# A change to a kernel

A Trainium2 kernel in raw Bass. Each change is traced through the code before it is run; then its result is given, and at the end why.

## The inputs

From the reference program:

~~~python
kernel_name = 'mk_seq_postln_d2_jaxref_r4_e9c903'
~~~

The reference program's inputs, by name, type and shape:

~~~text
L0_attn_x: float32 [8, 512, 256]
L0_attn_Wqkv: float32 [256, 768]
L0_attn_Wproj: float32 [256, 256]
L0_attn_bproj: float32 [256]
L0_attn_alpha: float32 [16]
L0_attn_beta: float32 [16]
L0_attn_gamma: float32 [16]
L0_attn_A: float32 [4, 32, 32]
L0_attn_Wphi1: float32 [4, 32, 16]
L0_attn_bphi1: float32 [4, 16]
L0_attn_Wphi2: float32 [4, 16, 4]
L0_attn_bphi2: float32 [4, 4]
L0_attn_Wpsi1: float32 [4, 32, 32]
L0_attn_bpsi1: float32 [4, 32]
L0_attn_ln_g: float32 [4, 32]
L0_attn_ln_b: float32 [4, 32]
L0_attn_Wpsi2: float32 [4, 32, 4]
L0_attn_bpsi2: float32 [4, 4]
L0_attn_mixing: float32 [4]
L0_attn_temp_scale: float32 []
L0_ffn_slot_query: float32 [1, 16, 256]
L0_ffn_d_Wq: float32 [256, 256]
L0_ffn_d_Wk: float32 [256, 256]
L0_ffn_d_Wv: float32 [256, 256]
L0_ffn_d_Wo: float32 [256, 256]
L0_ffn_d_bq: float32 [256]
L0_ffn_d_bk: float32 [256]
L0_ffn_d_bv: float32 [256]
L0_ffn_d_bo: float32 [256]
L0_ffn_c_Wq: float32 [256, 256]
L0_ffn_c_Wk: float32 [256, 256]
L0_ffn_c_Wv: float32 [256, 256]
L0_ffn_c_Wo: float32 [256, 256]
L0_ffn_c_bq: float32 [256]
L0_ffn_c_bk: float32 [256]
L0_ffn_c_bv: float32 [256]
L0_ffn_c_bo: float32 [256]
L0_ffn_e_ln_g: float32 [16, 256]
L0_ffn_e_ln_b: float32 [16, 256]
L0_ffn_e_W1: float32 [16, 256, 1024]
L0_ffn_e_b1: float32 [16, 1024]
L0_ffn_e_Wg: float32 [16, 256, 1024]
L0_ffn_e_bg: float32 [16, 1024]
L0_ffn_e_W2: float32 [16, 1024, 256]
L0_ffn_e_b2: float32 [16, 256]
L1_attn_Wq: float32 [256, 256]
L1_attn_Wk: float32 [256, 256]
L1_attn_Wv: float32 [256, 256]
L1_attn_Wo: float32 [256, 256]
L1_attn_gn_weight: float32 [256]
L1_attn_gn_bias: float32 [256]
L1_ffn_wqkv: float32 [2, 256, 1536]
L1_ffn_q_scale: float32 [2, 64]
L1_ffn_k_scale: float32 [2, 64]
L1_ffn_wo: float32 [2, 512, 256]
L1_ffn_ln_g: float32 [2, 256]
L1_ffn_ln_b: float32 [2, 256]
L1_ffn_w1: float32 [2, 256, 1364]
L1_ffn_b1: float32 [2, 1364]
L1_ffn_w2: float32 [2, 682, 256]
L1_ffn_b2: float32 [2, 256]
~~~

## The kernel

This version passes the check below. Parts that the changes do not touch are left out, as marked.

~~~python
import concourse.bass as bass
from concourse import mybir
from contextlib import ExitStack
F32 = mybir.dt.float32
BF16 = mybir.dt.bfloat16
ACT = mybir.ActivationFunctionType
ALU = mybir.AluOpType
AX = mybir.AxisListType
P = 128
SEQS, TOKENS, CH = 8, 512, 256
TILES = TOKENS // P
CHUNKS = CH // P
EPS = 1e-5
def split(ap, *sizes):
    names = "abcd"[:len(sizes)]
    return ap.rearrange(f"p ({' '.join(names)}) -> p {' '.join(names)}", **dict(zip(names, sizes)))
# ... lines 17 to 20 left out
def repeated(ap, count):
    return ap.unsqueeze(1).to_broadcast([ap.shape[0], count] + list(ap.shape[1:]))
# ... lines 23 to 25 left out
    def wait_ge(self, sem, value):
        if isinstance(sem, str):
            value += self.continues.get(sem, ("", 0))[1] if value else 0
            sem = self.s[sem]
        if value > self.seen.get(id(sem), 0):
            self.seen[id(sem)] = value
            self.e.wait_ge(sem, value)
class Chain:
    def __init__(self, sem):
        self.sem, self.n = sem, 0
    def up(self):
        self.n += 1
        return self.sem
class Ring:
    def __init__(self, banks, uses, counts):
        self.banks, self.place, self.uses, self.counts = banks, {u: n for n, u in enumerate(uses)}, uses, counts
    def bank(self, use):
        return self.banks[self.place[use] % len(self.banks)]
# ... lines 44 to 53 left out
    def take(self, n):
        at = self.at
        self.at += -(-n // 16) * 16
        assert self.at <= self.end, (self.at, self.end)
        return self.arena[:, at:at + n]
# ... lines 59 to 94 left out
MISC = ("qk", "v", "shift", "gate", "slot", "proj", "turn0", "turn1")
class Block1:
# ... lines 97 to 100 left out
    def layout1(self):
# ... lines 102 to 123 left out
        self.few, self.dens = r.take(64), r.take(4 * TOKENS)
# ... lines 125 to 138 left out
        uses = [x for x in EARLY1 if x[0] in MISC]
# ... lines 140 to 156 left out
        before = None
# ... lines 158 to 191 left out
        ex, v, bank = self.ex[k % 3], self.values[b % 2], self.psum[:, 5 + u % 2]
# ... lines 193 to 203 left out
        bank = self.psum[:, 7]
# ... lines 205 to 260 left out
        s, S = self.s, self.S
# ... lines 262 to 316 left out
        s, S, bank = self.s, self.S, self.psum[:, 7]
# ... lines 318 to 364 left out
        s, S = self.s, self.S
        own = self.own1 = Chain(s["a_dve"])
# ... lines 367 to 374 left out
        before = None
# ... lines 376 to 397 left out
        s, S, own = self.s, self.S, self.own1
# ... lines 399 to 420 left out
        s, own, g = self.s, self.own1, n % 4
# ... lines 422 to 434 left out
        s, own, bank = self.s, self.own1, self.psum[:, 7]
# ... lines 436 to 452 left out
            e.tensor_tensor(x, x, bank[:, 0:CH], ALU.add).then_inc(s["a_x"], 1)
# ... lines 454 to 460 left out
            e.tensor_copy(self.xT[:, unit, 0, 1:], bank).then_inc(s["a_xTd"], 1)
# ... lines 462 to 474 left out
            e.tensor_copy(self.const, bank[:, 0:2]).then_inc(s["s_con"], 1)
# ... lines 476 to 489 left out
        s, S, own, gated = self.s, self.S, self.own1, self.s["a_gated"]
# ... lines 491 to 522 left out
        own = self.ownp1 = Chain(s["a_pool"])
# ... lines 524 to 546 left out
    def gpsimd1_task(self, e, w, kind, unit, index):
        s, own = self.s, self.ownp1
        if kind == "qk" and unit >= 2:
            self.cut1(e, w, own, s["a_cutp"], unit, index)
        elif kind == "v" and index == 0:
            w.wait_ge("n%d" % unit, 16)
            w.wait_ge("l_small", 16)
            e.tensor_tensor(self.x_nat[:, unit], self.x_nat[:, unit], repeated(self.S("a_bproj"), TILES), ALU.add).then_inc(s["a_bias"], 1)
        elif kind == "gather":
# ... lines 556 to 563 left out
            e.dma_start(self.few, self.dens_dram[unit, 0].rearrange("j t -> (j t)").rearrange("(p n) -> p n", p=P)).then_inc(s["a_den_l"], 16)
        elif kind == "inverse":
            w.wait_ge("a_inv", unit + 1)
            e.dma_start(self.dens_dram[unit, 1].rearrange("j t -> (j t)").rearrange("(p n) -> p n", p=P), self.few).then_inc(s["a_inv_s"], 16)
# ... lines 568 to 570 left out
        elif kind == "norm":
            w.wait_ge("a_stat", unit + 1)
# ... lines 573 to 607 left out
    def load1(self, e, kind, *sequences):
        xT = split(self.dram["xT"], SEQS, CHUNKS, TOKENS)
        for b in sequences:
            if kind == "x":
                e.dma_start(self.xT[:, b, :, 1:], xT[:, b]).then_inc(self.s["x%d" % b], 16)
            else:
                e.dma_start(self.x_nat[:, b], self.dram["x"][b].rearrange("(t p) c -> p t c", p=P)).then_inc(self.s["n%d" % b], 16)
    def fetch1(self, e, w, u):
        s, (half, g2) = self.s, divmod(u, 2)
        w.wait_ge("a_st0", 48 * (half + 1))
        w.wait_ge("a_st1", 48 * (half + 1))
        if u >= 4:
            w.wait_ge("a_exp", 16 * (u - 3))
        for side in range(2):
            e.dma_start(split(self.stack[u % 4].bitcast(BF16), 2, UNIT * TOKENS)[0:STACK, side],
                        self.stacks_dram[half, side, :, g2 * UNIT * TOKENS:(g2 + 1) * UNIT * TOKENS]).then_inc(s["a_fetch%d" % (u % 4)], 16)
# ... lines 624 to 647 left out
class Block2:
# ... lines 649 to 687 left out
    def tensor2_slot(self, e, w, n):
        s, ps, a, b, c = self.s, self.psum, n, n - 1, n - 2
        if n == 0:
            w.wait_ge("a_m", 512)
            w.wait_ge("s_met", 1)
            w.wait_ge("s_con", 1)
        for t in range(2):
            if a < SEQS:
                w.wait_ge("a_xTa", a + 1)
                w.wait_ge("a_xTd", a + 1)
                if a:
                    w.wait_ge("s_add", 2 * (a - 1) + t + 1)
# ... lines 700 to 702 left out
            if 0 <= b < SEQS:
                w.wait_ge("s_norm", 2 * b + t + 1)
                if b:
                    w.wait_ge("s_aT", 2 * (b - 1) + t + 1)
                else:
                    w.wait_ge("a_e", 512)
# ... lines 709 to 859 left out
    def bank2(self, w, kind, unit):
        uses = self.uses2
        place = uses.index((kind, unit))
        if place >= 2:
            kind, unit = uses[place - 2]
            w.wait_ge(*{"vo": ("c_cp", unit + 1), "pT0": ("c_aT", 2 * unit + 1), "pT1": ("c_aT", 2 * unit + 2), "turn0": ("c_xT0", unit + 1), "turn1": ("c_xT1", unit + 1)}[kind])
        return self.psum[:, 4 + place % 2]
    @property
    def uses2(self):
        uses = []
# ... lines 870 to 872 left out
    def scalar2_slot(self, e, w, n):
        s, ps, a, b = self.s, self.psum, n, n - 1
        for t in range(2):
            if a < SEQS:
                work = split(self.work2[a % 2][:, 0:1024], 2, TOKENS)
                st = self.work2[a % 2][:, 1024:]
                w.wait_ge("s_neg", 2 * a + t + 1)
                e.activation(work[:, t], work[:, t], ACT.Exp, bias=st[:, t:t + 1], accum_out=st[:, 4 + t:5 + t]).then_inc(s["s_exp"], 1)
            if 0 <= b < SEQS:
# ... lines 882 to 884 left out
                e.activation(self.aT2[b % 2][:, :, t], split(ps[:, 2 + t], TILES, P), ACT.Copy).then_inc(s["s_aT"], 1)
    def scalar2_queries(self, e, w, units):
        for unit in units:
            b, f = QUERIES[unit]
            w.wait_ge("q_mm", unit + 1)
            e.activation(self.query(b)[:, f], self.psum[:, 7], ACT.Identity, bias=self.S("c_bq")[:, f:f + 1]).then_inc(self.s["q_x"], 1)
    def scalar2(self, e, w):
# ... lines 892 to 894 left out
        for q in range(4):
# ... lines 896 to 902 left out
            for n in range(2):
# ... lines 904 to 906 left out
                e.activation(hidT[:, 4 * n:4 * n + 4], split(ps[:, 4 + n], 4, P), ACT.Copy).then_inc(s["x_hidT"], 1)
            self.scalar2_queries(e, w, self.queries_in(q, 2))
            self.scalar2_queries(e, w, self.queries_in(q, 3))
        for n in range(SEQS + 4):
            a, c, d, f = n, n - 2, n - 4, n - 3
            if 0 <= c < SEQS:
                if c >= 2:
                    w.wait_ge("c_av", 2 * (c - 1))
                for pair in range(2):
                    w.wait_ge("c_turn", 2 * c + pair + 1)
                    e.activation(self.p2[c % 2][:, 2 * pair:2 * pair + 2].rearrange("p a b c -> p (a b c)"), ps[:, self.place2("pT%d" % pair, c)], ACT.Copy).then_inc(s["c_aT"], 1)
            if a < SEQS:
# ... lines 919 to 921 left out
                e.activation(self.vo[a % 3].rearrange("p a b -> p (a b)"), ps[:, self.place2("vo", a)], ACT.Copy).then_inc(s["c_cp"], 1)
# ... lines 923 to 934 left out
            if 0 <= d < SEQS:
                for k in range(CHUNKS):
                    w.wait_ge("c_put%d" % k, d + 1)
                    e.activation(self.xT[:, d, k, 1:], ps[:, self.place2("turn%d" % k, d)], ACT.Copy).then_inc(s["c_xT%d" % k], 1)
# ... lines 939 to 942 left out
    def vector2_slot(self, e, w, n):
# ... lines 944 to 947 left out
        if a < SEQS:
            work = split(self.work2[a % 2][:, 0:1024], 2, TOKENS)
            st = self.work2[a % 2][:, 1024:]
            for t in range(2):
# ... lines 952 to 954 left out
                e.tensor_scalar(work[:, t], ps[:, t], self.const[:, t:t + 1], None, ALU.add).then_inc(s["s_add"], 1)
                w.wait_ge("s_add", 2 * a + t + 1)
                e.tensor_reduce(st[:, t:t + 1], work[:, t], AX.X, ALU.max, negate=True).then_inc(s["s_neg"], 1)
# ... lines 958 to 963 left out
        if a < SEQS:
            own = self.own1
            for t in range(2):
                w.wait_ge("s_exp", 2 * a + t + 1)
                e.reciprocal(st[:, 8 + t:9 + t], st[:, 4 + t:5 + t]).then_inc(own.up(), 1)
                w.wait_ge(own.sem, own.n)
                e.tensor_scalar(work[:, t], work[:, t], st[:, 8 + t:9 + t], None, ALU.mult).then_inc(s["s_norm"], 1)
    def vector2(self, e, w):
        s, S, ps, own = self.s, self.S, self.psum, self.own1
        o, h, tmp, st = self.o2, self.h2, self.tmp2, self.st2
# ... lines 974 to 983 left out
        e.bn_stats(st[:, 0:6], o).then_inc(own.up(), 1)
        w.wait_ge(own.sem, own.n)
        e.bn_aggr(st[:, 6:8], st[:, 0:6]).then_inc(s["h_p"], 1)
# ... lines 987 to 989 left out
        e.tensor_scalar(h, o, st[:, 6:7], st[:, 8:9], ALU.subtract, ALU.mult).then_inc(own.up(), 1)
# ... lines 991 to 1017 left out
        for n, (bias, scale) in enumerate((("c_bk", 0.25), ("c_bv", 1.0))):
# ... lines 1019 to 1027 left out
        for n in range(SEQS + 2):
# ... lines 1029 to 1035 left out
            if a < SEQS:
# ... lines 1037 to 1043 left out
                e.tensor_tensor(x.rearrange("p (g r s) -> p r g s", r=4, s=SLOTS2), scores, spread(split(mx, 4, 16), [P, 4, 16, SLOTS2]), ALU.subtract).then_inc(s["c_sub"], 1)
            if 0 <= c < SEQS:
# ... lines 1046 to 1052 left out
                self.stats_of(e, w, "c_x", [2 * c + 1, 2 * c + 1, 2 * c + 2, 2 * c + 2], self.norm2[c % 2], self.x_nat[:, c], s["c_stat"])
        self.vector3_slot(e, w, 0)
    def gpsimd2_slot(self, e, w, n):
        c = n - 2
        if c >= 0:
            w.wait_ge("s_take", c + 1)
            e.tensor_tensor(self.x_nat[:, c], self.x_nat[:, c], repeated(self.S("c_bo"), TILES), ALU.add).then_inc(self.s["s_bias"], 1)
    def gpsimd2(self, e, w):
        s, st, own = self.s, self.st2, self.ownp1
        e.memset(self.padded, 0.0).then_inc(s["h_zero"], 1)
        w.wait_ge("h_p", 1)
        e.tensor_scalar(st[:, 9:10], st[:, 7:8], EPS, None, ALU.add).then_inc(s["h_p"], 1)
        w.wait_ge("h_p", 2)
        e.tensor_tensor(st[:, 8:9], st[:, 9:10], self.half[:, 0:1], ALU.pow).then_inc(s["h_p"], 1)
        for b in range(SEQS):
            self.gpsimd2_values(e, w, b)
        for n in range(SEQS + 2):
# ... lines 1070 to 1073 left out
            if n >= 1 and n - 1 < SEQS:
# ... lines 1075 to 1079 left out
                self.rsqrt(e, w, small, own.sem)
# ... lines 1081 to 1083 left out
    def gpsimd2_values(self, e, w, b):
        w.wait_ge("k_kv", 2)
        for f in range(CHUNKS):
            vb = split(self.kvT[:, 1, f], SEQS, SLOTS2)[:, b]
            i = e.tensor_tensor(split(self.vblk[b][:, f], 8, SLOTS2), repeated(vb, 8), spread(self.S("head_at"), [P, 8, SLOTS2]), ALU.mult)
        i.then_inc(self.s["c_vb"], 1)
    def sync2(self, e, w):
# ... lines 1091 to 1100 left out
        w.wait_ge("a_xTd", SEQS)
# ... lines 1102 to 1105 left out
        for n, name in enumerate(("e_b1", "e_bg")):
# ... lines 1107 to 1117 left out
H3, HD3 = 8, 32
SLOTS3 = SEQS + 3
class Block3:
    SEMS = ["l_r", "l_decay"]
    CONTINUES = {
# ... lines 1123 to 1129 stand in the diff
        ring = Columns(self.arena, self.ring2_at, self.R + 22336)
        self.wq3, self.wkv3, self.wo3 = split(ring.take(512), CHUNKS, CH), split(ring.take(1024), CHUNKS, 2 * CH), split(ring.take(512), CHUNKS, CH)
        self.decay3 = [split(ring.take(1024), CHUNKS, TOKENS) for _ in range(2)]
        low = Columns(self.arena, self.R, self.R + 8224)
        self.a3 = [split(low.take(4 * TOKENS), 4, TOKENS) for _ in range(2)]
        self.qk3 = [split(r.take(2048), 2, CHUNKS, TOKENS) for r in (ring, low)]
        nat = [r.take(2048) for r in (ring, low)]
        self.kn3, self.vn3 = ([split(n[:, at:at + 1024], TILES, CH) for n in nat] for at in (0, 1024))
# ... lines 1138 to 1170 stand in the diff
        if b is not None:
            self.tensor3_y(e, w, b, 0)
            self.tensor3_own(e, w, b, 1)
        if a is not None:
            self.tensor3_values(e, w, a, 0)
# ... lines 1176 to 1190 stand in the diff
            w.wait_ge(*emptied)
        return self.psum[:, self.ring3.bank((kind, unit, index))]
    def tensor3_project(self, e, w, kind, b, g):
        w.wait_ge("c_xT0", b + 1)
        w.wait_ge("c_xT1", b + 1)
        bank = self.bank3(w, kind, b, g)
        weights = self.wq3 if kind == "q" else self.wkv3
        for c in range(CHUNKS):
            i = e.matmul(bank, weights[:, c, g * P:(g + 1) * P], self.xT[:, b, c, 1:], start=c == 0, stop=c == 1)
        i.then_inc(self.s["r_pq"], 1)
    def tensor3_values(self, e, w, b, pair):
        bank = self.bank3(w, "nat", b, pair)
        for n in range(2):
            for c in range(CHUNKS):
                at = 1 + (2 * pair + n) * P
                i = e.matmul(bank[:, n * CH:(n + 1) * CH], self.xT[:, b, c, at:at + P], self.wkv3[:, c, CH:], start=c == 0, stop=c == 1)
# ... lines 1207 to 1213 stand in the diff
    def tensor3_state(self, e, w, b, g):
# ... lines 1215 to 1221 stand in the diff
    def tensor3_own(self, e, w, b, g):
        qk = self.qk3[b % 2]
        w.wait_ge("r_qk", 4 * b + 4)
        if b == 0 and g == 0:
            w.wait_ge("c_sub", SEQS)
# ... lines 1227 to 1234 stand in the diff
                r = slice(32 * j, 32 * j + 32)
                i = e.matmul(self.psum[:, 2 + j, cols], qk[r, 1, g, cols], qk[r, 0, g, cols], start=True, stop=True)
        i.then_inc(self.s["r_own"], 1)
    def tensor3_y(self, e, w, b, g):
        qk, vn, a, s3, bank = self.qk3[b % 2], self.vn3[b % 2], self.a3[g], self.state3[g], self.psum[:, 6 + g]
        if b:
            w.wait_ge("r_yn", 2 * (b - 1) + g + 1)
# ... lines 1242 to 1245 left out
        w.wait_ge("r_a", 8 * b + 4 * g + 4)
        for t in range(1, TILES):
            cols = slice(t * P, (t + 1) * P)
            e.matmul(bank[:, cols], s3[:, t - 1], qk[:, 0, g, cols], start=t == 1, stop=False, skip_group_check=True)
        for t in range(TILES):
            cols = slice(t * P, (t + 1) * P)
            for j in range(4):
# ... lines 1253 to 1266 stand in the diff
                i = e.matmul(bank[:, t * CH:(t + 1) * CH], yn[:, g, n * P:(n + 1) * P], self.wo3[:, g], start=g == 0, stop=g == 1)
        i.then_inc(self.s["r_wo"], 1)
    def tensor3_turn(self, e, w, b):
        w.wait_ge("r_norm", b + 1)
        for c in range(CHUNKS):
            bank = self.bank3(w, "turn%d" % c, b, 0)
            for t in range(TILES):
                i = e.transpose(bank[:, t * P:(t + 1) * P], self.x_nat[:, b, t, c * P:(c + 1) * P], self.ident)
            i.then_inc(self.s["r_put%d" % c], 1)
    def scalar3(self, e, w):
# ... lines 1277 to 1312 stand in the diff
        if b is not None:
# ... lines 1314 to 1331 stand in the diff
        w.wait_ge("l_decay", 32)
        if b >= 2:
            w.wait_ge("r_y", 2 * (b - 1))
        e.tensor_tensor(self.qk3[b % 2][:, side, g], self.psum[:, self.ring3.bank((kind, b, g))], self.decay3[side][:, g], ALU.mult).then_inc(self.s["r_qk"], 1)
    def vector3_state(self, e, w, b, g):
# ... lines 1337 to 1343 stand in the diff
            w.wait_ge("r_y", 2 * (b - 1) + g + 1)
# ... lines 1345 to 1401 stand in the diff
        e.dma_start(self.wq3, split(d["r_WqT"], CHUNKS, CH)).then_inc(self.s["l_r"], 16)
        e.dma_start(self.wkv3, split(d["r_WkvT"], CHUNKS, 2 * CH)).then_inc(self.s["l_r"], 16)
        e.dma_start(self.wo3, split(d["r_WoT"], CHUNKS, CH)).then_inc(self.s["l_r"], 16)
        for n, name in enumerate(("decay_q", "decay_k")):
# ... lines 1406 to 1430 left out
class Block4:
    SEMS = ["m_shifted", "l_wqk4", "l_wv4", "l_wo4", "l_w1", "l_w2", "l_rot", "t_qa", "t_rn", "m_hTa", "m_gelu", "m_half", "m_hp", "m_gate", "m_lin", "m_w2", "t_o"]
    CONTINUES = {
        "t_qk": ("x_up", 16), "t_v": ("x_turn", 8), "t_turn": ("s_turn", 16), "t_sc": ("s_sc", 16), "t_pT": ("c_turn", 16), "t_av": ("c_av", 16), "t_wo": ("q_mm", 16),
        "m_back0": ("s_take", 8), "m_back1": ("c_sc", 8),
        "t_qp": ("c_exp", 8), "t_sq": ("s_exp", 16), "t_vn": ("a_vr", 48), "t_pTa": ("c_aT", 16), "t_oa": ("c_cp", 8), "t_exp": ("x_act", 16), "m_yTa": ("x_hidT", 8),
        "t_pna": ("s_aT", 16),
        "t_kT": ("x_mul", 4), "t_ss": ("x_back", 4), "t_rot": ("h_v", 5), "t_max": ("c_rden", 8), "t_neg": ("c_sub", 8), "t_pn": ("c_x", 16),
        "t_rden": ("a_xTd", 8), "t_pTd": ("s_add", 16), "t_x": ("a_x", 48), "t_norm": ("s_norm", 16), "m_stat": ("a_stat", 24), "m_norm": ("a_norm", 16),
        "m_hTd": ("s_neg", 16), "m_hid": ("k_kv", 2), "m_xw": ("s_gath", 8), "m_yTd": ("x_out", 5), "f_add": ("a_m", 544), "f_stat": ("a_prep", 32),
        "f_norm": ("a_out", 48), "m_rstd": ("a_rstd", 24), "m_bias": ("c_mul", 8), "f_rstd": ("s_bias", 8), "t_rotary": ("a_cutp", 44)}
    def layout4(self):
        top = Columns(self.arena, self.END - 10240, self.END)
        self.wqkv4, self.wo4 = split(top.take(3072), CHUNKS, 3, H4 * HD4), split(top.take(1024), PAIRS, CH)
        self.w1, self.w2 = split(top.take(3072), CHUNKS, 2, HID_TILES, P), split(top.take(1792), HID_TILES + 1, CH)
        small = Columns(self.arena, self.small_from, self.small_from + 3152)
# ... lines 1447 to 1450 left out
        self.qT = [split(r.take(512), PAIRS, P) for _ in range(2)]
        self.probs = [r.take(2080) for _ in range(2)]
        self.work4 = [r.take(2080) for _ in range(2)]
        self.kT = split(r.take(2048), PAIRS, TILES * P)
        self.vn = [r.take(512) for _ in range(4)]
        self.pT = [split(r.take(512), 2, 2, P) for _ in range(4)]
        self.hn = r.take(1024)
        self.norm4 = [r.take(48) for _ in range(2)]
        self.hT = split(r.take(1024), CHUNKS, TOKENS)
        self.hidden = [r.take(512) for _ in range(HID_TILES - 1)] + [r.take(256)]
        self.kept_dram = self.nc.dram_tensor("kept_x", (SEQS, P, TILES * CH), F32).ap()
        uses = []
        for n in range(SLOTS4):
            b, c = n - 1, n - 2
            for part in (1, 2, 3, 4):
                if part == 1 and 0 <= b < TILES4:
                    uses += [("q", b, 0), ("k", b, 0)]
                uses += [(kind, m, index) for m, kind, index in mlp_pieces(n, part) if kind != "shift" and (kind != "down" or index % 2 == 0)]
                if part == 1 and 0 <= b < TILES4:
                    uses += [("s", b, index) for index in range(4)]
                if part == 2 and 0 <= c < TILES4:
                    uses += [("w", c, index) for index in range(4)]
        self.ring4 = Ring([3, 4, 6, 7], uses, None)
    def bank4(self, kind, m, index):
        return self.psum[:, self.ring4.bank((kind, m, index))]
    def emptied4(self, w, kind, m, index):
# ... lines 1477 to 1479 left out
        kind, m, index = self.ring4.uses[place]
        w.wait_ge(*{
            "q": ("t_qp", m + 1), "k": ("t_kT", m + 1), "s": ("t_max", 4 * m + index + 1), "w": ("t_pTa" if index % 2 else "t_pTd", 2 * m + index // 2 + 1),
# ... lines 1483 to 1513 left out
    def tensor4_project(self, e, w, i, side):
# ... lines 1515 to 1519 left out
        else:
            w.wait_ge("r_xTb", SEQS)
            w.wait_ge("r_xTa", SEQS)
# ... lines 1523 to 1528 left out
    def tensor4_values(self, e, w, i):
        l, b, t = i // LAYER, i // TILES % SEQS, i % TILES
        w.wait_ge("l_wv4", 16 * (l + 1))
        if i >= 4:
            w.wait_ge("t_x", i - 3)
# ... lines 1534 to 1541 left out
    def tensor4_turn(self, e, w, i, side):
        bank = self.bank4("qk"[side], i, 0)
# ... lines 1544 to 1546 left out
        else:
            w.wait_ge("t_norm", i + 1)
        for pair in range(PAIRS):
# ... lines 1550 to 1570 left out
        bank = split(self.bank4("w", i, pair), 2, 2, P)
# ... lines 1572 to 1581 left out
    def tensor4_attend(self, e, w, i):
# ... lines 1583 to 1586 left out
        if not first:
            w.wait_ge("t_x", i)
        for pair in range(PAIRS):
            if pair % 2:
                w.wait_ge("t_pTa", 2 * i + pair // 2 + 1)
            else:
                w.wait_ge("t_pTd", 2 * i + pair // 2 + 1)
# ... lines 1594 to 1610 left out
    def tensor4_out(self, e, w, i):
# ... lines 1612 to 1614 left out
        if i + 4 > TILES4:
            w.wait_ge("t_x", i)
        for pair in range(PAIRS):
            k = e.matmul(self.psum[:, 2, 0:CH], self.o4[0][:, pair * P:(pair + 1) * P], self.wo4[:, pair], start=pair == 0, stop=pair == 3)
        k.then_inc(self.s["t_wo"], 1)
    def tensor4_mlp(self, e, w, slot, part):
        s = self.s
        for m, kind, index in mlp_pieces(slot, part):
# ... lines 1623 to 1644 left out
            elif kind == "hT":
                w.wait_ge("m_norm", m + 1)
# ... lines 1647 to 1662 left out
    def scalar4(self, e, w):
        for n in range(SLOTS4):
# ... lines 1665 to 1672 left out
            if d is not None and d % TILES:
                w.wait_ge("t_av", d + 1)
                w.wait_ge("t_wo", d)
                e.activation(self.o4[0], self.psum[:, 2], ACT.Copy).then_inc(self.s["t_oa"], 1)
# ... lines 1677 to 1689 left out
    def scalar4_divide(self, e, w, i):
        at, pr, rden = 0 if i % TILES else P, split(self.probs[i % 2][:, 0:2048], H4, 2 * P), self.probs[i % 2][:, 2064:2072]
        w.wait_ge("t_rden", i + 1)
        for pair in (1, 3):
# ... lines 1694 to 1696 left out
    def scalar4_queries(self, e, w, i):
# ... lines 1698 to 1700 left out
        e.activation(self.qT[i % 2], split(self.bank4("q", i, 0), PAIRS, P), ACT.Copy).then_inc(self.s["t_qp"], 1)
# ... lines 1702 to 1707 left out
    def scalar4_values(self, e, w, i):
# ... lines 1709 to 1711 left out
        e.activation(self.vn[i % 4], self.psum[:, 2], ACT.Copy).then_inc(self.s["t_vn"], 1)
    def scalar4_exp(self, e, w, i, half):
# ... lines 1714 to 1716 left out
        w.wait_ge("t_neg", 2 * i + half + 1)
# ... lines 1718 to 1720 left out
    def scalar4_weights(self, e, w, i, pair):
# ... lines 1722 to 1726 left out
        e.activation(self.pT[pair][:, :, at:], b4[:, :, at:], ACT.Copy).then_inc(self.s["t_pTa"], 1)
    def scalar4_mlp(self, e, w, slot, part):
        s, S = self.s, self.S
        for m, kind, index in mlp_pieces(slot, part):
# ... lines 1731 to 1734 left out
            if kind == "back" and index:
                w.wait_ge("m_back1", m + 1)
                e.activation(self.xT[:, b, 1, 1:], bank, ACT.Copy).then_inc(s["m_yTa"], 1)
            elif kind == "hT" and index:
                w.wait_ge("m_hp", 2 * m + 2)
                w.wait_ge("l_late", 16)
                e.activation(self.hT[:, 1], bank, ACT.Identity, bias=S(f"l_b{l}")[:, 1:2], scale=S(f"l_g{l}")[:, 1:2]).then_inc(s["m_hTa"], 1)
            elif kind == "gate":
# ... lines 1743 to 1745 left out
                e.activation(self.hidden[index], bank[:, 0:self.hidden[index].shape[1]], ACT.Gelu, bias=split(S(f"b_1{l}"), 2, HID_TILES)[:, 1, index:index + 1]).then_inc(s["m_gelu"], 1)
    def vector4(self, e, w):
        for n in range(SLOTS4):
# ... lines 1749 to 1769 left out
            if d is not None:
# ... lines 1771 to 1774 left out
                e.tensor_tensor(x, x, self.psum[:, 2, 0:CH], ALU.add).then_inc(self.s["t_x"], 1)
# ... lines 1776 to 1783 left out
    def vector4_divide(self, e, w, i):
# ... lines 1785 to 1788 left out
        e.reciprocal(rden, den).then_inc(self.s["t_rden"], 1)
        w.wait_ge("t_rden", i + 1)
        for pair in (0, 2):
# ... lines 1792 to 1794 left out
    def vector4_max(self, e, w, i, half):
# ... lines 1796 to 1800 left out
        w.wait_ge("t_sc", 2 * i + half + 1)
# ... lines 1802 to 1809 left out
        w.wait_ge("t_max", 4 * i + 2 * half + 2)
# ... lines 1811 to 1837 left out
        for half in range(2):
# ... lines 1839 to 1841 left out
    def vector4_scale(self, e, w, i):
# ... lines 1843 to 1846 left out
        e.tensor_tensor(x, x, spread(work[:, 2072:2080], [P, H4, HD4]), ALU.mult).then_inc(self.s["t_norm"], 1)
    def vector4_weights(self, e, w, i, pair):
# ... lines 1849 to 1853 left out
        e.tensor_copy(self.pT[pair][:, :, at:], b4[:, :, at:]).then_inc(self.s["t_pTd"], 1)
    def vector4_mlp(self, e, w, slot, part):
        s, S, own = self.s, self.S, self.own1
# ... lines 1857 to 1865 left out
        for m, kind, index in mlp_pieces(slot, part):
# ... lines 1867 to 1888 left out
            if kind == "back" and not index:
                w.wait_ge("m_back0", m + 1)
                e.tensor_copy(self.xT[:, b, 0, 1:], bank).then_inc(s["m_yTd"], 1)
# ... lines 1892 to 1901 left out
        s, own, b, some = self.s, self.own1, m % SEQS, slice(2 * pair, 2 * pair + 2)
        x, small = self.x_nat[:, b, some], self.norm4[1]
# ... lines 1904 to 1919 left out
    def gpsimd4(self, e, w):
        s, own = self.s, self.ownp1
        self.gpsimd4_rotary(e, w, 0)
        for n in range(SLOTS4):
            if n == TILES4 // 2 - 3:
                self.gpsimd4_rotary(e, w, 1)
            if n < TILES4:
# ... lines 1927 to 1931 left out
                if n >= 2:
                    w.wait_ge("t_norm", n - 1)
                    w.wait_ge("t_exp", 2 * (n - 1))
                e.tensor_tensor(rn, ss, self.half[:, 0:16], ALU.pow).then_inc(s["t_rn"], 1)
# ... lines 1936 to 1940 left out
    def gpsimd4_rotary(self, e, w, l):
        rot = self.rot[l]
        w.wait_ge("l_rot", 16 * (l + 1))
        for at, scales in ((0, rot[:, 1024:1152]), (512, rot[:, 1152:1280])):
            table = split(rot[:, at:at + 512], TILES, 2 * HD4)
            e.tensor_tensor(table, table, repeated(scales, TILES), ALU.mult).then_inc(self.s["t_rotary"], 1)
    def gpsimd4_mlp(self, e, w, slot):
        s = self.s
        for m in range(MLPS):
# ... lines 1950 to 1952 left out
            if r == 0:
# ... lines 1954 to 1956 left out
                w.wait_ge("t_x", 4 * m + 4)
                e.tensor_copy(split(self.hn, TILES, CH)[:, :, 0:P], x[:, :, 0:P]).then_inc(s["m_half"], 1)
                w.wait_ge("m_stat", m + 1)
                self.rsqrt(e, w, self.norm4[0], s["m_rstd"])
            elif r == 1:
# ... lines 1962 to 1964 left out
                e.tensor_tensor(x, x, repeated(self.S(f"b_2{l}"), TILES), ALU.add).then_inc(s["m_bias"], 1)
            elif r == 6 and m == MLPS - 1:
                small, own = self.norm4[1], self.ownp1
                for pair in range(2):
                    some = slice(2 * pair, 2 * pair + 2)
                    w.wait_ge("f_stat", SEQS + pair)
                    e.tensor_scalar(small[:, 36:40][:, some], split(small[:, 24:32], TILES, 2)[:, some, 1], EPS, None, ALU.add).then_inc(own.up(), 1)
                    w.wait_ge(own.sem, own.n)
                    e.tensor_tensor(small[:, 32:36][:, some], small[:, 36:40][:, some], self.half[:, 0:2], ALU.pow).then_inc(s["f_rstd"], 1)
# ... lines 1974 to 1976 left out
    def sync4(self, e, w):
# ... lines 1978 to 1987 left out
        for b in range(SEQS):
            w.wait_ge("r_norm", b + 1)
            e.dma_start(self.kept_dram[b], self.x_nat[:, b].rearrange("p t c -> p (t c)")).then_inc(s["x%d" % b], 16)
# ... lines 1991 to 2015 left out
        for pair in range(2):
# ... lines 2017 to 2021 left out
    def shift4(self, e, w, m):
        x, h, done = self.x_nat[:, m % SEQS, :, P:], split(self.hn, TILES, CH)[:, :, P:], self.s["m_shifted"]
# ... lines 2024 to 2031 left out
class Program(Block1, Block2, Block3, Block4):
# ... lines 2033 to 2056 left out
        self.x_nat = split(r.take(SEQS * TILES * CH), SEQS, TILES, CH)
        self.xT = split(r.take(SEQS * CHUNKS * (TOKENS + 1)), SEQS, CHUNKS, TOKENS + 1)
        self.pieces = {"keep": r.take(self.dram["keep"].shape[-1])}
        self.half, self.ident16 = r.take(64), r.take(64).bitcast(BF16)
# ... lines 2061 to 2069 left out
    def S(self, name):
        group, at, n = self.small_at[name]
        return self.pieces[group][:, at:at + n]
# ... lines 2073 to 2096 left out
    def sync(self, e, w):
        s, d = self.s, self.dram
        xT = split(d["xT"], SEQS, CHUNKS, TOKENS)
# ... lines 2100 to 2108 left out
    def stats_of(self, e, w, name, values, small, x, done):
        stats, mv, own = split(small[:, 0:24], TILES, 6), split(small[:, 24:32], TILES, 2), self.own1
        for t in range(TILES):
            w.wait_ge(name, values[t])
            e.bn_stats(stats[:, t], x[:, t]).then_inc(own.up(), 1)
        w.wait_ge(own.sem, own.n)
        for t in range(TILES):
            i = e.bn_aggr(mv[:, t], stats[:, t])
        i.then_inc(done, 1)
    def rsqrt(self, e, w, small, done):
        own, mv = self.ownp1, split(small[:, 24:32], TILES, 2)
        e.tensor_scalar(small[:, 36:40], mv[:, :, 1], EPS, None, ALU.add).then_inc(own.up(), 1)
        w.wait_ge(own.sem, own.n)
        e.tensor_tensor(small[:, 32:36], small[:, 36:40], self.half[:, 0:TILES], ALU.pow).then_inc(done, 1)
    def normalise(self, e, small, x, done):
        mv = split(small[:, 24:32], TILES, 2)
        for t in range(TILES):
            i = e.tensor_scalar(x[:, t], x[:, t], mv[:, t, 0:1], small[:, 32 + t:33 + t], ALU.subtract, ALU.mult)
        i.then_inc(done, 1)
# ... lines 2128 to 2135 left out
def _constants():
# ... lines 2137 to 2156 left out
    half = np.arange(0, 64, 2, dtype=f4)
# ... lines 2158 to 2184 left out
    big, small = {}, {}
# ... lines 2186 to 2219 left out
        small[n] = col2(D[n])
    for n in ("d_bv", "d_bo", "c_bo"):
        small[n] = bc(D[n])
# ... lines 2223 to 2268 left out
def kernel(**inputs):
# ... lines 2270 to 2273 left out
    dram = {n: nc.dram_tensor(f"in_{n}", a.shape, mybir.dt.float32, kind="ExternalInput").ap() for n, a in arrays.items()}
# ... lines 2275 to 2278 left out
~~~

## The check

Each version is built for the chip and then run in the instruction-level simulator with its race detector on. The run must end, and the outputs must be finite and agree with the reference within bounds. A version can fail by a data race, a semaphore race, a deadlock, NaN or inf, wrong values, a read of memory that it has not written, or a refusal by the build. The simulator fills memory that was never written with NaN and refuses most reads of bytes that still belong to an earlier tile.

## Change 1, to the kernel above

~~~diff
--- before.py
+++ after.py
@@ -1123,7 +1123,7 @@
         "r_pq": ("a_qk", 32), "r_nat": ("a_v", 32), "r_kt": ("a_exp", 512), "r_st": ("a_shift", 32), "r_own": ("a_av", 128), "r_y": ("a_max", 512), "r_stat": ("a_gate", 9),
         "r_wo": ("a_proj", 32), "r_put0": ("a_put0", 16), "r_put1": ("a_put1", 16),
         "r_qk": ("a_m", 512), "r_mask": ("a_out", 32), "r_a": ("a_scale", 32), "r_sq": ("a_cutv", 4), "r_mean": ("a_inv", 8),
-        "r_var": ("a_setup", 1), "r_yn": ("s_con", 1), "r_x": ("a_x", 32), "r_sn": ("a_stat", 16), "r_norm": ("a_norm", 8),
+        "r_var": ("a_setup", 1), "r_yn": ("a_e", 512), "r_coef": ("s_con", 1), "r_x": ("a_x", 32), "r_sn": ("a_stat", 16), "r_norm": ("s_met", 1),
         "r_vn": ("a_vr", 32), "r_kn": ("q_x", 16), "r_xTa": ("a_xTa", 16), "r_xTb": ("a_whole", 40),
         "r_cum": ("a_cutp", 28), "r_rs": ("a_bias", 8), "r_rstd": ("a_rstd", 16)}
     def layout3(self):
@@ -1138,33 +1138,30 @@
         self.state3 = [split(ring.take(3 * P), 3, P) for _ in range(2)]
         self.yn3 = [split(ring.take(2 * TOKENS), 2, TOKENS) for _ in range(2)]
         few = Columns(self.arena, self.R + 8224, self.R + 8224 + 512)
-        self.st3 = [few.take(32) for _ in range(2)]
+        self.st3 = split(few.take(64), 2, 32)
         self.norm3 = [few.take(64) for _ in range(2)]
         uses = []
         for n in range(SLOTS3):
-            a, b, c, d = n < SEQS, 0 <= n - 1 < SEQS, 0 <= n - 2 < SEQS, 0 <= n - 3
-            uses += [("q", n, 0), ("q", n, 1)] * a + [("st", n - 1, 0), ("st", n - 1, 1)] * b + [("turn0", n - 3, 0), ("turn1", n - 3, 0)] * d
-            uses += [("k", n, 0), ("k", n, 1), ("nat", n, 0), ("nat", n, 1), ("kt", n, 0), ("kt", n, 1)] * a
-            uses += [("wo", n - 2, 0), ("wo", n - 2, 1)] * c + [("stat", n - 1, 0), ("stat", n - 1, 1)] * b
+            uses += [("q", n, 0), ("q", n, 1), ("k", n, 0), ("k", n, 1), ("nat", n, 0), ("nat", n, 1)] * (n < SEQS)
+            uses += [("turn0", n - 3, 0), ("turn1", n - 3, 0)] * (0 <= n - 3)
         self.ring3 = Ring([0, 1], uses, {
-            "turn0": ("r_xTb", 1, 1, 1), "turn1": ("r_xTa", 1, 1, 1), "q": ("r_qk", 4, 1, 1), "k": ("r_qk", 4, 3, 1), "st": ("r_mask", 2, 1, 1),
-            "nat": ("r_vn", 2, 1, 1), "kt": ("r_kn", 2, 1, 1), "stat": ("r_mean", 2, 1, 1), "wo": ("r_x", 2, 1, 1)})
+            "turn0": ("r_xTb", 1, 1, 1), "turn1": ("r_xTa", 1, 1, 1), "q": ("r_qk", 4, 1, 1), "k": ("r_qk", 4, 3, 1), "nat": ("r_vn", 2, 1, 1)})
     def tensor3(self, e, w):
         for n in range(1, SLOTS3):
             self.tensor3_slot(e, w, n)
     def tensor3_slot(self, e, w, n):
         w.wait_ge("l_r", 48)
         w.wait_ge("c_sub", SEQS)
-        a, b = n if n < SEQS else None, n - 1 if 0 <= n - 1 < SEQS else None
+        a, b, c, d = (k if 0 <= k < SEQS else None for k in (n, n - 1, n - 2, n - 3))
         if a is not None:
             self.tensor3_project(e, w, "q", a, 0)
+        if b is not None:
+            self.tensor3_own(e, w, b, 0)
+        if a is not None:
             self.tensor3_project(e, w, "q", a, 1)
         if b is not None:
             self.tensor3_state(e, w, b, 0)
             self.tensor3_state(e, w, b, 1)
-            self.tensor3_own(e, w, b, 0)
-        if n >= 3:
-            self.tensor3_turn(e, w, n - 3)
         if a is not None:
             self.tensor3_project(e, w, "k", a, 0)
             self.tensor3_project(e, w, "k", a, 1)
@@ -1176,15 +1173,18 @@
             self.tensor3_values(e, w, a, 1)
         if b is not None:
             self.tensor3_y(e, w, b, 1)
+            w.wait_ge("r_a", 8 * b + 8)
         if a is not None:
             self.tensor3_keys(e, w, a, 0)
             self.tensor3_keys(e, w, a, 1)
-        if 0 <= n - 2 < SEQS:
-            self.tensor3_out(e, w, n - 2, 0)
-            self.tensor3_out(e, w, n - 2, 1)
+        if d is not None:
+            self.tensor3_turn(e, w, d)
+        if c is not None:
+            self.tensor3_out(e, w, c, 0)
         if b is not None:
-            self.tensor3_stat(e, w, b, 0)
-            self.tensor3_stat(e, w, b, 1)
+            self.tensor3_stat(e, w, b)
+        if c is not None:
+            self.tensor3_out(e, w, c, 1)
     def bank3(self, w, kind, unit, index):
         emptied = self.ring3.emptied((kind, unit, index))
         if emptied:
@@ -1207,7 +1207,7 @@
         i.then_inc(self.s["r_nat"], 1)
     def tensor3_keys(self, e, w, b, g):
         w.wait_ge("r_qk", 4 * b + 3 + g)
-        bank = self.bank3(w, "kt", b, g)
+        bank = self.psum[:, 2 + g]
         for t in range(TILES):
             i = e.transpose(bank[:, t * P:(t + 1) * P], self.qk3[b % 2][:, 1, g, t * P:(t + 1) * P], self.ident)
         i.then_inc(self.s["r_kt"], 1)
@@ -1215,7 +1215,8 @@
         kn, vn = self.kn3[b % 2], self.vn3[b % 2]
         w.wait_ge("r_kn", 2 * b + g + 1)
         w.wait_ge("r_vn", 2 * b + 2)
-        bank = self.bank3(w, "st", b, g)
+        w.wait_ge("r_a", 8 * b + 4)
+        bank = self.psum[:, 2 + g]
         for t in range(3):
             i = e.matmul(bank[:, t * P:(t + 1) * P], kn[:, t, g * P:(g + 1) * P], vn[:, t, g * P:(g + 1) * P], start=True, stop=True)
         i.then_inc(self.s["r_st"], 1)
@@ -1227,8 +1228,14 @@
             w.wait_ge("c_xT0", SEQS)
             w.wait_ge("c_xT1", SEQS)
             w.wait_ge("c_aT", 2 * SEQS)
+        elif g == 0:
+            w.wait_ge("r_kn", 2 * b + 2)
+            w.wait_ge("r_mean", b)
+            if b >= 2:
+                w.wait_ge("r_x", 2 * (b - 1))
         else:
-            w.wait_ge("r_a", 8 * b + 4 * g)
+            w.wait_ge("r_a", 8 * b + 4)
+            w.wait_ge("r_mask", 2 * b + 2)
         for t in range(TILES):
             cols = slice(t * P, (t + 1) * P)
             for j in range(4):
@@ -1253,14 +1260,16 @@
                 i = e.matmul(bank[32 * j:32 * j + 32, cols], vn[:, t, g * P + 32 * j:g * P + 32 * j + 32], a[:, j, cols],
                              start=False, stop=True, skip_group_check=True)
         i.then_inc(self.s["r_y"], 1)
-    def tensor3_stat(self, e, w, b, g):
-        w.wait_ge("r_sq", 2 * b + g + 1)
-        bank = self.bank3(w, "stat", b, g)
-        e.matmul(bank[:, 0:2], self.S("same_head32"), self.st3[g][:, 6:8], start=True, stop=True).then_inc(self.s["r_stat"], 1)
+    def tensor3_stat(self, e, w, b):
+        w.wait_ge("r_sq", 2 * b + 2)
+        if b + 1 < SEQS:
+            w.wait_ge("r_kn", 2 * (b + 1) + 1)
+        for g in range(2):
+            i = e.matmul(self.psum[:, 2, 2 * g:2 * g + 2], self.S("same_head32"), self.st3[:, g, 6:8], start=True, stop=True)
+        i.then_inc(self.s["r_stat"], 1)
     def tensor3_out(self, e, w, b, pair):
-        yn = self.yn3[b % 2]
+        yn, bank = self.yn3[b % 2], self.psum[:, 4 + pair]
         w.wait_ge("r_yn", 2 * b + 2)
-        bank = self.bank3(w, "wo", b, pair)
         for t in range(2):
             n = 2 * pair + t
             for g in range(2):
@@ -1277,36 +1286,50 @@
         for n in range(1, SLOTS3):
             self.scalar3_slot(e, w, n)
     def scalar3_slot(self, e, w, n):
-        if n >= 3:
-            b = n - 3
-            w.wait_ge("r_put0", b + 1)
-            e.activation(self.xT[:, b, 0, 1:], self.psum[:, self.ring3.bank(("turn0", b, 0))], ACT.Copy).then_inc(self.s["r_xTb"], 1)
-            w.wait_ge("r_put1", b + 1)
-            e.activation(self.xT[:, b, 1, 1:], self.psum[:, self.ring3.bank(("turn1", b, 0))], ACT.Copy).then_inc(self.s["r_xTa"], 1)
-        if n < SEQS:
-            if n >= 2:
-                w.wait_ge("r_y", 2 * (n - 1))
+        a, c, d = (k if 0 <= k < SEQS else None for k in (n, n - 2, n - 3))
+        if d is not None:
+            small, x = self.norm3[d % 2], self.x_nat[:, d]
+            w.wait_ge("r_rstd", d + 1)
+            for t in range(TILES):
+                i = e.activation(x[:, t], x[:, t], ACT.Identity, scale=small[:, 32 + t:33 + t], bias=small[:, 44 + t:45 + t])
+            i.then_inc(self.s["r_norm"], 1)
+        if c is not None:
+            for g in range(2):
+                w.wait_ge("r_coef", c + 1)
+                if c >= 2:
+                    w.wait_ge("r_wo", 2 * (c - 1))
+                e.activation(self.yn3[c % 2][:, g], self.psum[:, 6 + g], ACT.Identity, scale=self.st3[:, g, 14:15], bias=self.st3[:, g, 16:17]).then_inc(self.s["r_yn"], 1)
+        if a is not None:
+            if a >= 2:
+                w.wait_ge("r_y", 2 * (a - 1))
             for pair in range(2):
-                w.wait_ge("r_nat", 2 * n + pair + 1)
-                e.activation(self.vn3[n % 2][:, 2 * pair:2 * pair + 2], split(self.psum[:, self.ring3.bank(("nat", n, pair))], 2, CH), ACT.Copy).then_inc(self.s["r_vn"], 1)
+                w.wait_ge("r_nat", 2 * a + pair + 1)
+                e.activation(self.vn3[a % 2][:, 2 * pair:2 * pair + 2], split(self.psum[:, self.ring3.bank(("nat", a, pair))], 2, CH), ACT.Copy).then_inc(self.s["r_vn"], 1)
             for g in range(2):
-                w.wait_ge("r_kt", 2 * n + g + 1)
-                e.activation(self.kn3[n % 2][:, :, g * P:(g + 1) * P], split(self.psum[:, self.ring3.bank(("kt", n, g))], TILES, P), ACT.Copy).then_inc(self.s["r_kn"], 1)
+                w.wait_ge("r_kt", 2 * a + g + 1)
+                e.activation(self.kn3[a % 2][:, :, g * P:(g + 1) * P], split(self.psum[:, 2 + g], TILES, P), ACT.Copy).then_inc(self.s["r_kn"], 1)
+        if d is not None:
+            for k, done in enumerate(("r_xTb", "r_xTa")):
+                w.wait_ge("r_put%d" % k, d + 1)
+                e.activation(self.xT[:, d, k, 1:], self.psum[:, self.ring3.bank(("turn%d" % k, d, 0))], ACT.Copy).then_inc(self.s[done], 1)
     def vector3(self, e, w):
         for n in range(1, SLOTS3):
             self.vector3_slot(e, w, n)
     def vector3_slot(self, e, w, n):
-        a, b, c = n if n < SEQS else None, n - 1 if 0 <= n - 1 < SEQS else None, n - 2 if 0 <= n - 2 < SEQS else None
+        a, b, c, d = (k if 0 <= k < SEQS else None for k in (n, n - 1, n - 2, n - 3))
+        if d is not None:
+            self.stats_of(e, w, "r_x", [2 * d + 1, 2 * d + 1, 2 * d + 2, 2 * d + 2], self.norm3[d % 2], self.x_nat[:, d], self.s["r_sn"])
         if a is not None:
             self.vector3_decay(e, w, "q", a, 0)
+        if b is not None:
+            self.vector3_own(e, w, b, 0)
+        if a is not None:
             self.vector3_decay(e, w, "q", a, 1)
-        if c is not None:
-            self.vector3_normed(e, w, c, 0)
-            self.vector3_normed(e, w, c, 1)
         if b is not None:
             self.vector3_state(e, w, b, 0)
             self.vector3_state(e, w, b, 1)
-            self.vector3_own(e, w, b, 0)
+        if c is not None:
+            self.vector3_coefficients(e, w, c)
         if a is not None:
             self.vector3_decay(e, w, "k", a, 0)
             self.vector3_decay(e, w, "k", a, 1)
@@ -1314,18 +1337,12 @@
             self.vector3_sums(e, w, b, 0)
             self.vector3_own(e, w, b, 1)
             self.vector3_sums(e, w, b, 1)
+            self.vector3_mean(e, w, b)
         if c is not None:
             for pair in range(2):
                 x = self.x_nat[:, c, 2 * pair:2 * pair + 2]
                 w.wait_ge("r_wo", 2 * c + pair + 1)
-                e.tensor_tensor(x, x, split(self.psum[:, self.ring3.bank(("wo", c, pair))], 2, CH), ALU.add).then_inc(self.s["r_x"], 1)
-            self.stats_of(e, w, "r_x", [2 * c + 1, 2 * c + 1, 2 * c + 2, 2 * c + 2], self.norm3[c % 2], self.x_nat[:, c], self.s["r_sn"])
-        if b is not None:
-            self.vector3_mean(e, w, b, 0)
-            self.vector3_mean(e, w, b, 1)
-        if c is not None:
-            w.wait_ge("r_rstd", c + 1)
-            self.normalise(e, self.norm3[c % 2], self.x_nat[:, c], self.s["r_norm"])
+                e.tensor_tensor(x, x, split(self.psum[:, 4 + pair], 2, CH), ALU.add).then_inc(self.s["r_x"], 1)
     def vector3_decay(self, e, w, kind, b, g):
         side = 1 if kind == "k" else 0
         w.wait_ge("r_pq", 4 * b + 2 * side + g + 1)
@@ -1337,7 +1354,7 @@
         w.wait_ge("r_st", 2 * b + g + 1)
         if b:
             w.wait_ge("r_y", 2 * (b - 1) + g + 1)
-        e.tensor_tensor(self.state3[g], split(self.psum[:, self.ring3.bank(("st", b, g)), 0:3 * P], 3, P), repeated(self.S("same_head32"), 3), ALU.mult).then_inc(self.s["r_mask"], 1)
+        e.tensor_tensor(self.state3[g], split(self.psum[:, 2 + g, 0:3 * P], 3, P), repeated(self.S("same_head32"), 3), ALU.mult).then_inc(self.s["r_mask"], 1)
     def vector3_own(self, e, w, b, g):
         w.wait_ge("r_own", 2 * b + g + 1)
         if b:
@@ -1345,57 +1362,59 @@
         for j in range(4):
             e.tensor_tensor(split(self.a3[g][:, j], TILES, P), split(self.psum[:, 2 + j], TILES, P), repeated(self.S("causal"), TILES), ALU.mult).then_inc(self.s["r_a"], 1)
     def vector3_sums(self, e, w, b, g):
-        own, st = self.own1, self.st3[g]
+        own, st = self.own1, self.st3[:, g]
         w.wait_ge("r_y", 2 * b + g + 1)
         e.bn_stats(st[:, 0:6], self.psum[:, 6 + g]).then_inc(own.up(), 1)
         w.wait_ge(own.sem, own.n)
         e.bn_aggr(st[:, 6:8], st[:, 0:6]).then_inc(own.up(), 1)
         w.wait_ge(own.sem, own.n)
         e.scalar_tensor_tensor(st[:, 7:8], st[:, 6:7], st[:, 6:7], st[:, 7:8], ALU.mult, ALU.add).then_inc(self.s["r_sq"], 1)
-    def vector3_mean(self, e, w, b, g):
-        own, st = self.own1, self.st3[g]
-        w.wait_ge("r_stat", 2 * b + g + 1)
-        e.tensor_scalar(st[:, 8:10], self.psum[:, self.ring3.bank(("stat", b, g)), 0:2], 1.0 / HD3, None, ALU.mult).then_inc(self.s["r_mean"], 1)
-        w.wait_ge("r_mean", 2 * b + g + 1)
-        e.tensor_tensor(st[:, 10:11], st[:, 8:9], st[:, 8:9], ALU.mult).then_inc(own.up(), 1)
-        w.wait_ge(own.sem, own.n)
-        e.tensor_tensor(st[:, 11:12], st[:, 9:10], st[:, 10:11], ALU.subtract).then_inc(self.s["r_var"], 1)
-    def vector3_normed(self, e, w, b, g):
-        own, st, S = self.own1, self.st3[g], self.S
-        w.wait_ge("r_rs", 2 * b + g + 1)
-        e.tensor_tensor(st[:, 14:15], st[:, 12:13], S("r_gw")[:, g:g + 1], ALU.mult).then_inc(own.up(), 1)
-        w.wait_ge(own.sem, own.n)
-        e.tensor_tensor(st[:, 15:16], st[:, 8:9], st[:, 14:15], ALU.mult).then_inc(own.up(), 1)
-        w.wait_ge(own.sem, own.n)
-        e.tensor_tensor(st[:, 16:17], S("r_gb")[:, g:g + 1], st[:, 15:16], ALU.subtract).then_inc(own.up(), 1)
-        w.wait_ge(own.sem, own.n)
-        if b >= 2:
-            w.wait_ge("r_wo", 2 * (b - 1))
-        e.tensor_scalar(self.yn3[b % 2][:, g], self.psum[:, 6 + g], st[:, 14:15], st[:, 16:17], ALU.mult, ALU.add).then_inc(self.s["r_yn"], 1)
+    def vector3_mean(self, e, w, b):
+        own, st = self.own1, self.st3
+        w.wait_ge("r_stat", b + 1)
+        e.tensor_scalar(st[:, :, 8:10], split(self.psum[:, 2, 0:4], 2, 2), 1.0 / HD3, None, ALU.mult).then_inc(self.s["r_mean"], 1)
+        w.wait_ge("r_mean", b + 1)
+        e.tensor_tensor(st[:, :, 10], st[:, :, 8], st[:, :, 8], ALU.mult).then_inc(own.up(), 1)
+        w.wait_ge(own.sem, own.n)
+        e.tensor_tensor(st[:, :, 11], st[:, :, 9], st[:, :, 10], ALU.subtract).then_inc(self.s["r_var"], 1)
+    def vector3_coefficients(self, e, w, b):
+        own, st, S = self.own1, self.st3, self.S
+        w.wait_ge("r_rs", b + 1)
+        if b:
+            w.wait_ge("r_yn", 2 * b)
+        e.tensor_tensor(st[:, :, 14], st[:, :, 12], S("r_gw"), ALU.mult).then_inc(own.up(), 1)
+        w.wait_ge(own.sem, own.n)
+        e.tensor_tensor(st[:, :, 15], st[:, :, 8], st[:, :, 14], ALU.mult).then_inc(own.up(), 1)
+        w.wait_ge(own.sem, own.n)
+        e.tensor_tensor(st[:, :, 16], S("r_gb"), st[:, :, 15], ALU.subtract).then_inc(self.s["r_coef"], 1)
     def gpsimd3(self, e, w):
-        for n in range(1, SLOTS3 - 1):
-            b, c = n - 1, n - 2
+        own = self.ownp1
+        for n in range(1, SLOTS3):
+            b, d = n - 1, n - 3
+            if d >= 0:
+                small = self.norm3[d % 2]
+                w.wait_ge("r_sn", d + 1)
+                e.tensor_scalar(small[:, 40:44], split(small[:, 24:32], TILES, 2)[:, :, 0], -1.0, None, ALU.mult).then_inc(own.up(), 1)
+                self.rsqrt(e, w, small, own.sem)
+                own.up()
+                w.wait_ge(own.sem, own.n)
+                e.tensor_tensor(small[:, 44:48], small[:, 40:44], small[:, 32:36], ALU.mult).then_inc(self.s["r_rstd"], 1)
             if b < SEQS:
                 self.gpsimd3_state(e, w, b, 0)
                 self.gpsimd3_state(e, w, b, 1)
-            if c >= 0:
-                w.wait_ge("r_sn", c + 1)
-                self.rsqrt(e, w, self.norm3[c % 2], self.s["r_rstd"])
-            if b < SEQS:
-                self.gpsimd3_rsqrt(e, w, b, 0)
-                self.gpsimd3_rsqrt(e, w, b, 1)
+                self.gpsimd3_rsqrt(e, w, b)
     def gpsimd3_state(self, e, w, b, g):
         own, s3 = self.ownp1, self.state3[g]
         w.wait_ge("r_mask", 2 * b + g + 1)
         e.tensor_tensor(s3[:, 1], s3[:, 1], s3[:, 0], ALU.add).then_inc(own.up(), 1)
         w.wait_ge(own.sem, own.n)
         e.tensor_tensor(s3[:, 2], s3[:, 2], s3[:, 1], ALU.add).then_inc(self.s["r_cum"], 1)
-    def gpsimd3_rsqrt(self, e, w, b, g):
-        own, st = self.ownp1, self.st3[g]
-        w.wait_ge("r_var", 2 * b + g + 1)
-        e.tensor_scalar(st[:, 13:14], st[:, 11:12], EPS, None, ALU.add).then_inc(own.up(), 1)
-        w.wait_ge(own.sem, own.n)
-        e.tensor_tensor(st[:, 12:13], st[:, 13:14], self.half[:, 0:1], ALU.pow).then_inc(self.s["r_rs"], 1)
+    def gpsimd3_rsqrt(self, e, w, b):
+        own, st = self.ownp1, self.st3
+        w.wait_ge("r_var", b + 1)
+        e.tensor_scalar(st[:, :, 13], st[:, :, 11], EPS, None, ALU.add).then_inc(own.up(), 1)
+        w.wait_ge(own.sem, own.n)
+        e.tensor_tensor(st[:, :, 12], st[:, :, 13], self.half[:, 0:2], ALU.pow).then_inc(self.s["r_rs"], 1)
     def sync3(self, e, w):
         d = self.dram
         w.wait_ge("x_up", 16)
~~~

### Trace

1. Inventory, in diff order.
   - `CONTINUES`: `r_yn` moves from `s_con` to `a_e` (base 512). New `r_coef` takes `s_con` (base 1). `r_norm` moves from `a_norm` (base 8) to `s_met` (base 1).
   - `layout3`: `st3` becomes one 2x32 view. The ring on banks 0 and 1 keeps only q, k, nat and turn.
   - `tensor3_slot`: new order. `own(b,0)` moves early, turn moves late, `stat` becomes one call, and there is a new wait `r_a` 8b+8.
   - `tensor3_keys` and `tensor3_state` use banks 2+g. `tensor3_stat` uses bank 2, columns 0:4. `tensor3_out` uses banks 4+pair.
   - `tensor3_own`: new waits for b>=1 at g=0, and `r_mask` 2b+2 at g=1 for every b.
   - `scalar3_slot`: takes over the normalisation (`r_norm`) and the group-norm output (`r_yn`).
   - `vector3_*`: merged mean, new `vector3_coefficients`, layer statistics moved one slot later.
   - `gpsimd3`: computes -mean*rstd into `small[:, 44:48]`; merged rsqrt.

2. Space. `few` holds 512 columns. `st3` takes 64, and two `norm3` of 64 take 128, so 192 in all, the same as before. `small` indices reach 48, below 64, and `stats_of` writes only 0:32. No overlap.

3. Ring. Slot 0 has six uses; q(1,0) is at place 6, bank 0, and its predecessor is nat(0,0), emptied at `r_vn` 1. Scalar still copies nat pairs in order. `r_qk` still goes q0, q1, k0, k1 per unit. At n=3 the PE issues q0, q1, k0, k1, nat0, nat1, then turn0, turn1, which matches the new use order. At n=8 to 10 only turns remain. The ring is consistent.

4. Does the slot cycle? At n=3: vector takes statistics of d=0 from `r_x` 2, finished at slot 2. Pool makes `r_rstd` 1, scalar makes `r_norm` 1, and the PE turns unit 0 late in the slot. `r_coef` for c=1 needs `r_rs` 2, and Pool issues that in slot 2 after `r_var` 2. `yn3` for c=1 then precedes `tensor3_y` of b=2: the PE waits for `r_yn` 2(b-1)+g+1 = 3+g, exactly c=1's values. No cycle shows inside this slot.

5. Banks 2 to 5 in a middle trip, b=3 (n=4). `own(3,0)` waits for `r_kn` 8 (keys of unit 3 copied), `r_mean` 3 (stat of unit 2 read), and `r_x` 4 (output of units 0 and 1 added). The last output written before it is c=1 in slot 3, whose `r_x` is 4. State waits for `r_a` 28, i.e. own(3,0) masked. `own(3,1)` waits for `r_mask` 8. Keys of unit 4 follow `r_a` 32. Stat(3) waits for `r_kn` 9, the copy of bank 2 by unit 4. These uses are closed by their waits.

6. First trip. In slot 0 `tensor3_keys` puts unit 0 in banks 2 and 3. In slot 1 `own(0,0)` writes banks 2 to 5. Is scalar's `r_kn` 2 waited for? The b=0, g=0 branch has `c_sub`, `c_xT0`, `c_xT1` and `c_aT`; `r_kn` sits only in the `elif`. The q(1,0) projection waits only for `r_vn` 1, and scalar copies kt after both nat pairs. The `c_xT` waits would cover the copy only if scalar's slot 0 precedes its last `c_xT` copies. That call's position is in left-out lines, so a race here is possible and not provable. The Trainium skill's PSUM page says two engines on the same bank and quadrant collide, so this would matter if it opens.

7. New operands. `activation` on `psum[:, 6+g]` takes [128,1] SBUF scale and bias, which is legal. `small[:, 44:48]` is written by Pool under `r_rstd` before scalar reads it; Pool's `own.up()` after `rsqrt(..., own.sem)` accounts for that increment. The bias -mean*rstd gives (x-mean)*rstd. Group norm computes x*s14 + (gb - mean*s14), the same as before. In `vector3_coefficients`, `r_yn` 2b protects columns 14 and 16 from being overwritten while scalar uses them. Column 8 is read here before `vector3_mean(b)` rewrites it on the same queue, with intervening waits.

8. Semaphore accounting. `wait_ge` adds a fixed constant: `value += self.continues.get(sem, ("", 0))[1]`. So each later base has to equal the count left by earlier blocks. For continuing names, the bases in Block4 against the new counts:
   - `t_x` on `a_x` 48: 32 + 16 `r_x`. Holds.
   - `m_stat` on `a_stat` 24: 16 + 8 `r_sn`. Holds.
   - `m_rstd` on `a_rstd` 24: 16 + 8. Holds.
   - `f_norm` on `a_out` 48: 32 + 16 `r_mask`. Holds.
   - `t_rotary` on `a_cutp` 44: 28 + 16 `r_cum`. Holds.
   - `m_norm` on `a_norm` 16: the old `r_norm` base was 8, plus eight increments, giving 16. Now `r_norm` increments `s_met`, and no other `r_` name maps to `a_norm`. The count stays 8.

9. Is this met by a wait? `tensor4_mlp` has `elif kind == "hT": w.wait_ge("m_norm", m + 1)`. For m=0 it waits for `a_norm` >= 17. After the first `m_norm` increment the semaphore is at 9. Could later units supply the missing eight? They would be m=1 to m=8, and each needs its sequence's `t_x` (`w.wait_ge("t_x", 4 * m + 4)` in Pool's half). `t_x` needs the PE's output projections. The PE queue is in order and is parked at unit 0's hT wait, so those projections are never issued. Vector, scalar and Pool then drain their ready work and stop.

10. Is a correction present elsewhere? The Block4 `CONTINUES` table is printed in full, and the diff has no hunk in it. `s_met`, `s_con` and `a_e` are not continued by Block4, so their new counts harm nothing. The `r_norm` waits in `sync4` and `tensor3_turn` use the new name mapping and are met: `s_met` runs from 1 to 9.

11. Weighing. Step 6 is a possible race that depends on unseen placement. Steps 8 and 9 are certain on every schedule: unit 0's transposes in Block4 wait for 17 on a semaphore that can reach only 9 by then. The forecast is a deadlock in the last block, with the first-slot bank race as the lesser alternative.

Verdict before the run: it deadlocks (chance of passing: 4 in 100).

### Result

The version deadlocked.

~~~text
DeadlockException: Deadlock detected!
simulate(): machine quiescent with 26 timeline(s) still parked — deadlock:
  core 0 I-15436: parked on SemWait { wait: SyncWait { sync_type: semaphore, id: 216, ant_name: Some("c_turn"), wait_mode: sem_ge_imm, wait_value: Some(42), wait_reg: None }, receive_overhead_ns: 8 }
  core 0 I-20476: parked on SemWait { wait: SyncWait { sync_type: semaphore, id: 244, ant_name: Some("m_hp"), wait_mode: sem_ge_imm, wait_value: Some(1), wait_reg: None }, receive_overhead_ns: 7 }
  core 0 I-24693: parked on SemWait { wait: SyncWait { sync_type: semaphore, id: 191, ant_name: Some("h_v"), wait_mode: sem_ge_imm, wait_value: Some(22), wait_reg: None }, receive_overhead_ns: 35 }
[cut]
~~~

## Trying a fix

Steps 8 and 9 found it. The parked wait on `m_hp` 1 fits unit 0's missing hT transposes; the PE's own `a_norm` 17 wait is presumably in the cut part. `m_norm` needs base 8. Step 6's unguarded banks get `r_kn` 2, since no printed line shows that an earlier wait covers that copy.

~~~diff
--- before.py
+++ after.py
@@ -1229,4 +1229,5 @@
             w.wait_ge("c_xT1", SEQS)
             w.wait_ge("c_aT", 2 * SEQS)
+            w.wait_ge("r_kn", 2)
         elif g == 0:
             w.wait_ge("r_kn", 2 * b + 2)
@@ -1456,5 +1457,5 @@
         "t_pna": ("s_aT", 16),
         "t_kT": ("x_mul", 4), "t_ss": ("x_back", 4), "t_rot": ("h_v", 5), "t_max": ("c_rden", 8), "t_neg": ("c_sub", 8), "t_pn": ("c_x", 16),
-        "t_rden": ("a_xTd", 8), "t_pTd": ("s_add", 16), "t_x": ("a_x", 48), "t_norm": ("s_norm", 16), "m_stat": ("a_stat", 24), "m_norm": ("a_norm", 16),
+        "t_rden": ("a_xTd", 8), "t_pTd": ("s_add", 16), "t_x": ("a_x", 48), "t_norm": ("s_norm", 16), "m_stat": ("a_stat", 24), "m_norm": ("a_norm", 8),
         "m_hTd": ("s_neg", 16), "m_hid": ("k_kv", 2), "m_xw": ("s_gath", 8), "m_yTd": ("x_out", 5), "f_add": ("a_m", 544), "f_stat": ("a_prep", 32),
         "f_norm": ("a_out", 48), "m_rstd": ("a_rstd", 24), "m_bias": ("c_mul", 8), "f_rstd": ("s_bias", 8), "t_rotary": ("a_cutp", 44)}
~~~

With base 8, unit 0's hT wait asks for 9, which the first `m_norm` increment supplies, and later units follow in step. The added `r_kn` 2 depends only on the slot 0 key copies, whose transposes precede it on the PE, so it should close no cycle. The main risk is a race or a stale base in left-out Block4 lines that the deadlock hid; the other printed bases add up, so a pass is likely. Chance of passing: 80 in 100.

The patched version passed the check.

The run confirms the new `m_norm` base; the patched version was not run on a chip. That hunk cures the deadlock and gives up nothing of the change. The `r_kn` hunk was not tested alone and guesses at where scalar's slot 0 is called, in lines left out, so "unguarded" is unproven. The order it asks for is one that the program needs, since `own(0,0)` writes banks 2 and 3, which those copies read; it is only unknown whether an earlier wait already gave that order. Returning `r_norm` to `a_norm` would also mend the count, at the price of part of the change.

## Why change 1 failed

The rule comes from the code: `wait_ge` adds a fixed constant, so a continued name's base must equal the count that its semaphore already holds. Before the change the eight increments of `"r_norm": ("a_norm", 8)` made the base of 16 exact.

A chip would hang too, since the Trainium skill's page on hangs lists unsatisfiable semaphore waits as a cause. Not run.

The trace in hindsight. The forecast of a deadlock was right, and steps 8 and 9 decided it.

Step 6 has one false phrase: "The q(1,0) projection waits only for `r_vn` 1". `tensor3_project` also waits for `c_xT0` and `c_xT1` at 2, and the slot for `l_r` 48 and `c_sub`.

The race doubt of step 6 rests on left-out lines. The failing version ran into its last block and its printed message names no race, but the patched version carries an added wait there, so its pass does not settle whether the copy was already covered. Step 9's claim that later units cannot supply the missing eight increments leans on slot code left out; the deadlock bears it out.

To carry over. When a change moves a counter to another semaphore, recount every later block's base on both the semaphore it leaves and the one it joins, since an untouched base on the abandoned semaphore can demand increments that no longer come.
